# A change to a kernel

A Trainium2 kernel in Tile for eight cores. Each change is traced through the code before it is run; then its result is given, and at the end why.

## The inputs

From the reference program:

~~~python
kernel_name = 'mk_xattn_ffn_d1_seqx_r8_015368'
~~~

The reference program's inputs, by name, type and shape, before any split over the cores:

~~~text
x: bfloat16 [16, 256, 128]
ctx_768: bfloat16 [16, 64, 96]
L0_xattn_Wq: bfloat16 [128, 512]
L0_xattn_Wk: bfloat16 [96, 512]
L0_xattn_Wv: bfloat16 [96, 512]
L0_xattn_Wout: bfloat16 [512, 128]
L0_xattn_bout: bfloat16 [128]
L0_ffn_W_router: bfloat16 [128, 8]
L0_ffn_W_gate: bfloat16 [8, 128, 256]
L0_ffn_b_gate: bfloat16 [8, 256]
L0_ffn_W_up: bfloat16 [8, 128, 256]
L0_ffn_b_up: bfloat16 [8, 256]
L0_ffn_W_out: bfloat16 [8, 256, 128]
L0_ffn_b_out: bfloat16 [8, 128]
~~~

## The kernel

This version passes the check below.

~~~python
import concourse.bass as bass
import concourse.tile as tile
from concourse import mybir
F32 = mybir.dt.float32
F16 = mybir.dt.float16
BF16 = mybir.dt.bfloat16
ACT = mybir.ActivationFunctionType
ALU = mybir.AluOpType
AX = mybir.AxisListType
CORES = ("core_a", "core_b", "hbm")
NB = 2
NT = 4
D = 128
E = 8
def input_shard_spec():
    return {"x": (CORES, None, None), "ctx_768": (CORES, None, None)}
def kernel(tc, ins, outs):
    nc = tc.nc
    out = outs[0]
    x, ctx = ins["x"], ins["ctx_768"]
    with (
        tc.tile_pool(name="const", bufs=1) as cp,
        tc.tile_pool(name="work", bufs=1) as wp,
        tc.tile_pool(name="ps", bufs=7, space=bass.MemoryType.PSUM) as pp,
        tc.tile_pool(name="psy", bufs=1, space=bass.MemoryType.PSUM) as yp,
        nc.allow_low_precision("fp16 softmax weights"),
    ):
        def bank(dt=F32):
            return pp.tile([128, 512 if dt == F32 else 1024], dt, tag="bank", name="bank")
        ctx_s = cp.tile([128, 96], BF16, name="ctx_s")
        nc.sync.dma_start(out=ctx_s[:], in_=ctx[:, :, :].rearrange("b k c -> (b k) c"))
        wq_s = cp.tile([128, 512], BF16, name="wq_s")
        nc.scalar.dma_start(out=wq_s[:], in_=ins["L0_xattn_Wq"][:, :])
        wk_s = cp.tile([96, 512], BF16, name="wk_s")
        nc.sync.dma_start(out=wk_s[:], in_=ins["L0_xattn_Wk"][:, :])
        x_s = cp.tile([128, NT, D], BF16, name="x_s")
        nc.sync.dma_start(out=x_s[:].rearrange("p (b t) d -> p b t d", b=2),
                          in_=x[:, :, :].rearrange("b (p t) d -> p b t d", t=2))
        wv_s = cp.tile([96, 512], BF16, name="wv_s")
        nc.scalar.dma_start(out=wv_s[:], in_=ins["L0_xattn_Wv"][:, :])
        wo_s = cp.tile([128, 4, D], BF16, name="wo_s")
        nc.scalar.dma_start(out=wo_s[:], in_=ins["L0_xattn_Wout"][:, :].rearrange("(c p) d -> p c d", p=128))
        bo_s = cp.tile([128, D], BF16, name="bo_s")
        nc.sync.dma_start(out=bo_s[:], in_=ins["L0_xattn_bout"][:].partition_broadcast(128))
        raw, row0 = {}, {}
        for nm_, key in (("u", "up"), ("g", "gate")):
            w_, b_ = ins[f"L0_ffn_W_{key}"], ins[f"L0_ffn_b_{key}"]
            raw[nm_] = cp.tile([128, E, 256], BF16, name="raw" + nm_)
            row0[nm_] = cp.tile([128, E, 256], BF16, name="row0" + nm_)
            nc.vector.memset(row0[nm_][0:1, :, :], 0.0)
            nc.sync.dma_start(out=raw[nm_][1:128, :, :], in_=w_[:, 1:128, :].rearrange("e d m -> d e m"))
            nc.sync.dma_start(out=raw[nm_][0:1, :, :], in_=b_[:, :].unsqueeze(0))
            nc.sync.dma_start(out=row0[nm_][1:128, :, :], in_=w_[:, 0, :].partition_broadcast(127))
        wr_s = cp.tile([128, E], BF16, name="wr_s")
        nc.sync.dma_start(out=wr_s[:], in_=ins["L0_ffn_W_router"][:, :])
        wr0_s = cp.tile([128, E], BF16, name="wr0_s")
        nc.sync.dma_start(out=wr0_s[:], in_=ins["L0_ffn_W_router"][0, :].partition_broadcast(128))
        w2_s = cp.tile([128, E, 2, D], BF16, name="w2_s")
        nc.sync.dma_start(out=w2_s[:], in_=ins["L0_ffn_W_out"][:, :, :].rearrange("e (c p) d -> p e c d", p=128))
        b2_s = cp.tile([E, D], BF16, name="b2_s")
        nc.sync.dma_start(out=b2_s[:], in_=ins["L0_ffn_b_out"][:, :])
        idb = cp.tile([128, 128], BF16, name="idb")
        nc.vector.memset(idb[:], 1.0)
        nc.gpsimd.affine_select(out=idb[:], in_=idb[:], compare_op=ALU.is_equal, fill=0.0, base=0,
                                pattern=[[-1, 128]], channel_multiplier=1)
        ktbd = cp.tile([128, 4, 2, 128], F16, name="ktbd")
        nc.vector.memset(ktbd[:], 0.0)
        mhalf = cp.tile([128, NT], F32, name="mhalf")
        nc.gpsimd.memset(mhalf[:], -0.5)
        idh = cp.tile([128, 128], F16, name="idh")
        nc.vector.tensor_copy(idh[:], idb[:])
        vtbd = cp.tile([128, NB, 4, 2, 64], F16, name="vtbd")
        nc.gpsimd.memset(vtbd[:], 0.0)
        idf = cp.tile([128, 128], F32, name="idf")
        nc.gpsimd.tensor_copy(idf[:], idb[:])
        hsel = cp.tile([128, 32], F16, name="hsel")
        nc.gpsimd.memset(hsel[:], 0.0)
        nc.gpsimd.memset(hsel[0:64, 0:31:10], 1.0)
        nc.gpsimd.memset(hsel[64:128, 1:32:10], 1.0)
        wo_h = cp.tile([128, 4, D], F16, name="wo_h")
        nc.gpsimd.tensor_copy(wo_h[:], wo_s[:])
        ebase = cp.tile([128, NT, E], F32, name="ebase")
        nc.gpsimd.memset(ebase[:], 2.718281828459045)
        xn2 = cp.tile([128, NT, D], F32, name="xn2")
        nc.gpsimd.memset(xn2[:, :, 0:1], 1.0)
        wr_f = cp.tile([128, E], F32, name="wr_f")
        nc.gpsimd.tensor_sub(wr_f[:], wr_s[:], wr0_s[:])
        wgt = {}
        for nm_ in ("g", "u"):
            wgt[nm_] = cp.tile([128, E, 256], BF16, name="w" + nm_)
        for q in range(4):
            for nm_ in ("g", "u"):
                nc.gpsimd.tensor_sub(wgt[nm_][:, 2 * q:2 * q + 2, :].rearrange("p e m -> p (e m)"),
                                     raw[nm_][:, 2 * q:2 * q + 2, :].rearrange("p e m -> p (e m)"),
                                     row0[nm_][:, 2 * q:2 * q + 2, :].rearrange("p e m -> p (e m)"))
        mv = cp.tile([128, NT, 2], F32, name="mv")
        st1 = cp.tile([128, NT, 6], F32, name="st1")
        rs = cp.tile([128, NT], F32, name="rs")
        for i in range(NT):
            nc.vector.bn_stats(st1[:, i, :], x_s[:, i, :])
            nc.vector.bn_aggr(mv[:, i, :], st1[:, i, :])
        ve = cp.tile([128, NT], F32, name="ve")
        nc.gpsimd.tensor_scalar(ve[:], mv[:, :, 1], 1e-5, None, ALU.add)
        nc.gpsimd.tensor_tensor(rs[:], ve[:], mhalf[:], ALU.pow)
        pt = bank(BF16)
        nc.tensor.transpose(pt[0:96, 0:128], ctx_s[:], idb[:])
        ctxT = cp.tile([96, 128], BF16, name="ctxT")
        nc.vector.tensor_copy(ctxT[:], pt[0:96, 0:128])
        pq = bank(BF16)
        for c in range(4):
            nc.tensor.transpose(pq[:, c * 128:(c + 1) * 128], wq_s[:, c * 128:(c + 1) * 128], idb[:])
        wqT = cp.tile([128, 512], F16, name="wqT")
        nc.scalar.copy(wqT[:], pq[:, 0:512])
        pk = bank()
        for c in range(4):
            nc.tensor.matmul(pk[:, c * 128:(c + 1) * 128], wk_s[:, c * 128:(c + 1) * 128], ctxT[:])
        for j in range(2):
            eng = nc.vector.tensor_copy if j == 0 else nc.scalar.copy
            eng(ktbd[64 * j:64 * j + 64, :, j, :],
                pk[64 * j:64 * j + 64, :].rearrange("p (c n) -> p c n", c=4))
        xn = cp.tile([128, NT, D], F16, name="xn")
        px = bank(F16)
        for i in range(NT):
            nc.vector.tensor_scalar(xn[:, i, :], x_s[:, i, :], mv[:, i, 0:1], rs[:, i:i + 1],
                                    ALU.subtract, ALU.mult)
        g_s = cp.tile([128, NB, 8, 64], F16, name="g_s")
        for half in range(2):
            pg = bank()
            for cc in range(2):
                c = 2 * half + cc
                nc.tensor.matmul(pg[:, cc * 256:(cc + 1) * 256], wqT[:, c * 128:(c + 1) * 128],
                                 ktbd[:, c, :, :].rearrange("p j n -> p (j n)"))
            nc.scalar.activation(
                g_s[:, :, 4 * half:4 * half + 4, :].rearrange("p b h k -> p h b k"),
                pg[:].rearrange("p (h b k) -> p h b k", h=4, b=2), ACT.Copy, scale=0.125)
        for i in range(NT):
            nc.tensor.transpose(px[:, i * 128:(i + 1) * 128], xn[:, i, :], idh[:])
        xnT = cp.tile([128, NT, 128], F16, name="xnT")
        nc.vector.tensor_copy(xnT[:].rearrange("p t n -> p (t n)"), px[:, 0:512])
        y = yp.tile([128, NT, D], F32, name="y")
        x1h = cp.tile([128, NT, D], F16, name="x1h")
        nm, pT, rh, pTn = {}, {}, {}, {}
        vw = cp.tile([128, NB, 4, D], F16, name="vw")
        xn2T = cp.tile([128, NT, 128], BF16, name="xn2T")
        xf = cp.tile([128, NT, 128], F32, name="xf")
        mv2 = cp.tile([128, NT, 2], F32, name="mv2")
        st2 = cp.tile([128, NT, 6], F32, name="st2")
        rs2 = cp.tile([128, NT], F32, name="rs2")
        ve2 = cp.tile([128, NT], F32, name="ve2")
        def s_max(i):
            b = i // 2
            s = bank()
            nc.tensor.matmul(s[:], xnT[:, i, :], g_s[:, b, :, :].rearrange("p h k -> p (h k)"))
            nm[i] = cp.tile([128, 8], BF16, name=f"nm{i}")
            nc.vector.tensor_reduce(nm[i][:], s[:].rearrange("p (h k) -> p h k", h=8), AX.X, ALU.max, negate=True)
        def values():
            pv = bank()
            for c in range(4):
                nc.tensor.matmul(pv[:, c * 128:(c + 1) * 128], wv_s[:, c * 128:(c + 1) * 128], ctxT[:])
            for j in range(2):
                nc.scalar.copy(vtbd[64 * j:64 * j + 64, :, :, j, :].rearrange("p b c k -> p c b k"),
                               pv[64 * j:64 * j + 64, :].rearrange("p (c b k) -> p c b k", c=4, b=2))
        def values2(b):
            pw = bank()
            for c in range(4):
                nc.tensor.matmul(pw[:, c * 128:(c + 1) * 128],
                                 vtbd[:, b, c, :, :].rearrange("p j k -> p (j k)"), wo_h[:, c, :])
            nc.scalar.copy(vw[:, b, :, :].rearrange("p c d -> p (c d)"), pw[:])
        def st_exp(i):
            b = i // 2
            st = bank()
            for c in range(4):
                o = st[:, c * 128:(c + 1) * 128]
                nc.tensor.matmul(o, g_s[:, b, 2 * c:2 * c + 2, :].rearrange("p h k -> p (h k)"), xnT[:, i, :],
                                 start=(c == 0), stop=False)
            for c in range(4):
                o = st[:, c * 128:(c + 1) * 128]
                for j in range(2):
                    nc.tensor.matmul(o[64 * j:64 * j + 64, :], nm[i][:, 2 * c + j:2 * c + j + 1].to_broadcast([128, 64]),
                                     idb[:], start=False, stop=(c == 3))
            pT[i] = cp.tile([128, 4, 128], F16, name=f"pT{i}")
            nc.scalar.activation(pT[i][:].rearrange("p c n -> p (c n)"), st[:], ACT.Exp)
        def sums(i):
            psm = bank()
            for c in range(4):
                nc.tensor.matmul(psm[:, 0:8], pT[i][:, c, :], hsel[:, c * 8:(c + 1) * 8], start=(c == 0), stop=(c == 3))
            rh[i] = cp.tile([128, 8], F16, name=f"rh{i}")
            nc.vector.reciprocal(rh[i][:], psm[:, 0:8])
        def norm(i):
            rb = bank()
            for c in range(4):
                for j in range(2):
                    nc.tensor.matmul(rb[64 * j:64 * j + 64, c * 128:(c + 1) * 128],
                                     rh[i][:, 2 * c + j:2 * c + j + 1].to_broadcast([128, 64]), idh[:])
            pTn[i] = cp.tile([128, 4, 128], F16, name=f"pTn{i}")
            nc.vector.tensor_tensor(pTn[i][:].rearrange("p c n -> p (c n)"),
                                    pT[i][:].rearrange("p c n -> p (c n)"), rb[:], ALU.mult)
        def av(i):
            b = i // 2
            nc.tensor.matmul(y[:, i, :], idb[:], x_s[:, i, :], start=True, stop=False)
            nc.tensor.matmul(y[:, i, :], idb[:], bo_s[:], start=False, stop=False)
            for c in range(4):
                nc.tensor.matmul(y[:, i, :], pTn[i][:, c, :], vw[:, b, c, :], start=False, stop=(c == 3))
            nc.scalar.copy(x1h[:, i, :], y[:, i, :])
            nc.vector.bn_stats(st2[:, i, :], y[:, i, :])
            nc.vector.bn_aggr(mv2[:, i, :], st2[:, i, :])
            nc.gpsimd.tensor_scalar(ve2[:, i:i + 1], mv2[:, i, 1:2], 1e-5, None, ALU.add)
            nc.gpsimd.tensor_tensor(rs2[:, i:i + 1], ve2[:, i:i + 1], mhalf[:, 0:1], ALU.pow)
        def ln2(i):
            nc.vector.tensor_scalar(xn2[:, i, 1:128], y[:, i, 1:128], mv2[:, i, 0:1], rs2[:, i:i + 1],
                                    ALU.subtract, ALU.mult)
            p2 = bank()
            nc.tensor.transpose(p2[:, 0:128], xn2[:, i, :], idf[:])
            nc.scalar.copy(xn2T[:, i, :], p2[:, 0:128])
            nc.vector.tensor_copy(xf[:, i, :], p2[:, 0:128])
        stages = [s_max, st_exp, sums, norm, av, ln2]
        for step in range(len(stages) + NT - 1):
            if step == 1:
                values()
            if step == 2:
                values2(0)
                values2(1)
            for i in range(NT):
                k = step - i
                if 0 <= k < len(stages):
                    stages[k](i)
        pl = bank()
        for i in range(NT):
            nc.tensor.matmul(pl[:, i * 8:(i + 1) * 8], xf[:, i, :], wr_f[:])
        lg = cp.tile([128, NT, E], F32, name="lg")
        nc.vector.tensor_copy(lg[:].rearrange("p t e -> p (t e)"), pl[:, 0:NT * E])
        srt = cp.tile([128, NT, 8], F32, name="srt")
        for i in range(NT):
            nc.vector.max(srt[:, i, :], lg[:, i, :])
        dl = cp.tile([128, NT, E], F32, name="dl")
        nc.vector.tensor_tensor(dl[:], lg[:], srt[:, :, 0:1].to_broadcast([128, NT, E]), ALU.subtract)
        ex = cp.tile([128, NT, E], F32, name="ex")
        nc.gpsimd.tensor_tensor(ex[:], ebase[:], dl[:], ALU.pow)
        mk = cp.tile([128, NT, E], F32, name="mk")
        nc.vector.tensor_tensor(mk[:], lg[:], srt[:, :, 1:2].to_broadcast([128, NT, E]), ALU.is_ge)
        ws = cp.tile([128, NT, E], F32, name="ws")
        nc.vector.tensor_tensor(ws[:], mk[:], ex[:], ALU.mult)
        z = cp.tile([128, NT], F32, name="z")
        nc.vector.tensor_reduce(z[:], ex[:], AX.X, ALU.add)
        z2 = cp.tile([128, NT], F32, name="z2")
        nc.vector.tensor_reduce(z2[:], ws[:], AX.X, ALU.add)
        zz = cp.tile([128, NT], F32, name="zz")
        nc.vector.scalar_tensor_tensor(zz[:], z[:], 1e-8, z2[:], ALU.mult, ALU.add)
        rz = cp.tile([128, NT], F32, name="rz")
        nc.vector.reciprocal(rz[:], zz[:])
        wh = cp.tile([128, NT, E], F16, name="wh")
        nc.vector.tensor_tensor(wh[:], ws[:], rz[:].unsqueeze(2).to_broadcast([128, NT, E]), ALU.mult)
        pwt = bank(F16)
        for i in range(NT):
            nc.tensor.transpose(pwt[0:8, i * 128:(i + 1) * 128], wh[:, i, :], idh[:])
        weT = cp.tile([8, 512], BF16, name="weT")
        nc.scalar.copy(weT[:], pwt[0:8, 0:512])
        xall = xn2T[:].rearrange("p t n -> p (t n)")
        sg = {}
        yf = bank()
        nc.tensor.matmul(yf[:], idh[:], x1h[:].rearrange("p t d -> p (t d)"), start=True, stop=False)
        for e in range(E):
            sg[e] = cp.tile([128, 2, 512], BF16, name=f"sg{e}")
            for c in range(2):
                pg = bank()
                nc.tensor.matmul(pg[:], wgt["g"][:, e, c * 128:(c + 1) * 128], xall)
                nc.scalar.activation(sg[e][:, c, :], pg[:], ACT.Silu)
            wb = bank()
            for i in range(NT):
                nc.tensor.matmul(wb[:, i * 128:(i + 1) * 128], wh[:, i, e:e + 1].to_broadcast([128, 128]), idh[:],
                                 start=(i == 0), stop=(i == 3))
            xw = cp.tile([128, 512], BF16, name=f"xw{e}")
            nc.vector.tensor_tensor(xw[:], xall, wb[:], ALU.mult)
            h = cp.tile([128, 2, 512], BF16, name=f"h{e}")
            for c in range(2):
                pu = bank()
                nc.tensor.matmul(pu[:], wgt["u"][:, e, c * 128:(c + 1) * 128], xw[:])
                nc.vector.tensor_tensor(h[:, c, :], pu[:], sg[e][:, c, :], ALU.mult)
            for i in range(NT):
                if e == 0:
                    nc.tensor.matmul(yf[:, i * 128:(i + 1) * 128], weT[:, i * 128:(i + 1) * 128], b2_s[:], start=False, stop=False)
                for c in range(2):
                    nc.tensor.matmul(yf[:, i * 128:(i + 1) * 128], h[:, c, i * 128:(i + 1) * 128], w2_s[:, e, c, :],
                                     start=False, stop=(e == E - 1 and i == NT - 1 and c == 1))
        mine = cp.tile([128, NT, D], BF16, name="mine")
        nc.vector.tensor_copy(mine[:, 0:2, :].rearrange("p t d -> p (t d)"), yf[:, 0:256])
        nc.scalar.copy(mine[:, 2:4, :].rearrange("p t d -> p (t d)"), yf[:, 256:512])
        every = cp.tile([128, 8, 512], BF16, name="every")
        with tc.collective(replica_groups=[list(range(8))], shared_outs=[every[:]], sems=1) as cc:
            (recv,) = cc.sems
            inc = cc.remote_dma_broadcast_einops(every[:], mine[:].rearrange("p t d -> p (t d)"),
                                                 remote_sem=recv, repeat="R p f -> S p R f")
            cc.wait_inc(recv, inc, acquire=[every[:]])
        ov = out[:, :, :].rearrange("r (p t) d -> p r (t d)", t=2)
        src = every[:].rearrange("p r (b f) -> p (r b) f", b=2)
        for k, eng in enumerate((nc.sync, nc.scalar)):
            eng.dma_start(out=ov[:, 8 * k:8 * k + 8, :], in_=src[:, 8 * k:8 * k + 8, :])
~~~

## The check

Each version is built for the chip and then run in the instruction-level simulator with its race detector on. The run must end, and the outputs must be finite and agree with the reference within bounds. A version can fail by a data race, a semaphore race, a deadlock, NaN or inf, wrong values, a read of memory that it has not written, or a refusal by the build. The simulator fills memory that was never written with NaN and refuses most reads of bytes that still belong to an earlier tile. Tile gives a tile its slot at its first write; tiles of one tag take their slots in the order in which the code first writes them, while other ready work may be reordered; a deadlock over slots is found when the kernel is built.

## Change 1, to the kernel above

~~~diff
--- before.py
+++ after.py
@@ -21,40 +21,39 @@
     with (
         tc.tile_pool(name="const", bufs=1) as cp,
         tc.tile_pool(name="work", bufs=1) as wp,
-        tc.tile_pool(name="ps", bufs=7, space=bass.MemoryType.PSUM) as pp,
-        tc.tile_pool(name="psy", bufs=1, space=bass.MemoryType.PSUM) as yp,
+        tc.tile_pool(name="ps", bufs=8, space=bass.MemoryType.PSUM) as pp,
         nc.allow_low_precision("fp16 softmax weights"),
     ):
         def bank(dt=F32):
             return pp.tile([128, 512 if dt == F32 else 1024], dt, tag="bank", name="bank")
         ctx_s = cp.tile([128, 96], BF16, name="ctx_s")
         nc.sync.dma_start(out=ctx_s[:], in_=ctx[:, :, :].rearrange("b k c -> (b k) c"))
-        wq_s = cp.tile([128, 512], BF16, name="wq_s")
-        nc.scalar.dma_start(out=wq_s[:], in_=ins["L0_xattn_Wq"][:, :])
         wk_s = cp.tile([96, 512], BF16, name="wk_s")
-        nc.sync.dma_start(out=wk_s[:], in_=ins["L0_xattn_Wk"][:, :])
+        nc.scalar.dma_start(out=wk_s[:], in_=ins["L0_xattn_Wk"][:, :])
         x_s = cp.tile([128, NT, D], BF16, name="x_s")
         nc.sync.dma_start(out=x_s[:].rearrange("p (b t) d -> p b t d", b=2),
                           in_=x[:, :, :].rearrange("b (p t) d -> p b t d", t=2))
+        wq_s = cp.tile([128, 512], BF16, name="wq_s")
+        nc.scalar.dma_start(out=wq_s[:], in_=ins["L0_xattn_Wq"][:, :])
         wv_s = cp.tile([96, 512], BF16, name="wv_s")
-        nc.scalar.dma_start(out=wv_s[:], in_=ins["L0_xattn_Wv"][:, :])
+        nc.sync.dma_start(out=wv_s[:], in_=ins["L0_xattn_Wv"][:, :])
         wo_s = cp.tile([128, 4, D], BF16, name="wo_s")
-        nc.scalar.dma_start(out=wo_s[:], in_=ins["L0_xattn_Wout"][:, :].rearrange("(c p) d -> p c d", p=128))
-        bo_s = cp.tile([128, D], BF16, name="bo_s")
-        nc.sync.dma_start(out=bo_s[:], in_=ins["L0_xattn_bout"][:].partition_broadcast(128))
-        raw, row0 = {}, {}
-        for nm_, key in (("u", "up"), ("g", "gate")):
-            w_, b_ = ins[f"L0_ffn_W_{key}"], ins[f"L0_ffn_b_{key}"]
+        nc.sync.dma_start(out=wo_s[:], in_=ins["L0_xattn_Wout"][:, :].rearrange("(c p) d -> p c d", p=128))
+        raw, row0, wgt = {}, {}, {}
+        for nm_, key in (("g", "gate"), ("u", "up")):
+            w_ = ins[f"L0_ffn_W_{key}"]
             raw[nm_] = cp.tile([128, E, 256], BF16, name="raw" + nm_)
             row0[nm_] = cp.tile([128, E, 256], BF16, name="row0" + nm_)
-            nc.vector.memset(row0[nm_][0:1, :, :], 0.0)
-            nc.sync.dma_start(out=raw[nm_][1:128, :, :], in_=w_[:, 1:128, :].rearrange("e d m -> d e m"))
-            nc.sync.dma_start(out=raw[nm_][0:1, :, :], in_=b_[:, :].unsqueeze(0))
-            nc.sync.dma_start(out=row0[nm_][1:128, :, :], in_=w_[:, 0, :].partition_broadcast(127))
-        wr_s = cp.tile([128, E], BF16, name="wr_s")
-        nc.sync.dma_start(out=wr_s[:], in_=ins["L0_ffn_W_router"][:, :])
-        wr0_s = cp.tile([128, E], BF16, name="wr0_s")
-        nc.sync.dma_start(out=wr0_s[:], in_=ins["L0_ffn_W_router"][0, :].partition_broadcast(128))
+            wgt[nm_] = cp.tile([128, E, 256], BF16, name="w" + nm_)
+            nc.sync.dma_start(out=row0[nm_][:], in_=w_[:, 0, :].partition_broadcast(128))
+            nc.sync.dma_start(out=raw[nm_][:], in_=w_[:, :, :].rearrange("e d m -> d e m"))
+            if nm_ == "g":
+                bo_s = cp.tile([128, D], BF16, name="bo_s")
+                nc.sync.dma_start(out=bo_s[:], in_=ins["L0_xattn_bout"][:].partition_broadcast(128))
+                wr_s = cp.tile([128, E], BF16, name="wr_s")
+                nc.sync.dma_start(out=wr_s[:], in_=ins["L0_ffn_W_router"][:, :])
+                wr0_s = cp.tile([128, E], BF16, name="wr0_s")
+                nc.sync.dma_start(out=wr0_s[:], in_=ins["L0_ffn_W_router"][0, :].partition_broadcast(128))
         w2_s = cp.tile([128, E, 2, D], BF16, name="w2_s")
         nc.sync.dma_start(out=w2_s[:], in_=ins["L0_ffn_W_out"][:, :, :].rearrange("e (c p) d -> p e c d", p=128))
         b2_s = cp.tile([E, D], BF16, name="b2_s")
@@ -63,36 +62,22 @@
         nc.vector.memset(idb[:], 1.0)
         nc.gpsimd.affine_select(out=idb[:], in_=idb[:], compare_op=ALU.is_equal, fill=0.0, base=0,
                                 pattern=[[-1, 128]], channel_multiplier=1)
-        ktbd = cp.tile([128, 4, 2, 128], F16, name="ktbd")
-        nc.vector.memset(ktbd[:], 0.0)
         mhalf = cp.tile([128, NT], F32, name="mhalf")
-        nc.gpsimd.memset(mhalf[:], -0.5)
+        nc.vector.memset(mhalf[:], -0.5)
+        hsel = cp.tile([128, 32], F16, name="hsel")
+        nc.vector.memset(hsel[:], 0.0)
+        nc.vector.memset(hsel[0:64, 0:31:10], 1.0)
+        nc.vector.memset(hsel[64:128, 1:32:10], 1.0)
+        xn2 = cp.tile([128, NT, D], F32, name="xn2")
+        nc.vector.memset(xn2[:, :, 0:1], 1.0)
         idh = cp.tile([128, 128], F16, name="idh")
         nc.vector.tensor_copy(idh[:], idb[:])
-        vtbd = cp.tile([128, NB, 4, 2, 64], F16, name="vtbd")
-        nc.gpsimd.memset(vtbd[:], 0.0)
         idf = cp.tile([128, 128], F32, name="idf")
-        nc.gpsimd.tensor_copy(idf[:], idb[:])
-        hsel = cp.tile([128, 32], F16, name="hsel")
-        nc.gpsimd.memset(hsel[:], 0.0)
-        nc.gpsimd.memset(hsel[0:64, 0:31:10], 1.0)
-        nc.gpsimd.memset(hsel[64:128, 1:32:10], 1.0)
+        nc.vector.tensor_copy(idf[:], idb[:])
         wo_h = cp.tile([128, 4, D], F16, name="wo_h")
         nc.gpsimd.tensor_copy(wo_h[:], wo_s[:])
-        ebase = cp.tile([128, NT, E], F32, name="ebase")
-        nc.gpsimd.memset(ebase[:], 2.718281828459045)
-        xn2 = cp.tile([128, NT, D], F32, name="xn2")
-        nc.gpsimd.memset(xn2[:, :, 0:1], 1.0)
         wr_f = cp.tile([128, E], F32, name="wr_f")
         nc.gpsimd.tensor_sub(wr_f[:], wr_s[:], wr0_s[:])
-        wgt = {}
-        for nm_ in ("g", "u"):
-            wgt[nm_] = cp.tile([128, E, 256], BF16, name="w" + nm_)
-        for q in range(4):
-            for nm_ in ("g", "u"):
-                nc.gpsimd.tensor_sub(wgt[nm_][:, 2 * q:2 * q + 2, :].rearrange("p e m -> p (e m)"),
-                                     raw[nm_][:, 2 * q:2 * q + 2, :].rearrange("p e m -> p (e m)"),
-                                     row0[nm_][:, 2 * q:2 * q + 2, :].rearrange("p e m -> p (e m)"))
         mv = cp.tile([128, NT, 2], F32, name="mv")
         st1 = cp.tile([128, NT, 6], F32, name="st1")
         rs = cp.tile([128, NT], F32, name="rs")
@@ -100,45 +85,58 @@
             nc.vector.bn_stats(st1[:, i, :], x_s[:, i, :])
             nc.vector.bn_aggr(mv[:, i, :], st1[:, i, :])
         ve = cp.tile([128, NT], F32, name="ve")
-        nc.gpsimd.tensor_scalar(ve[:], mv[:, :, 1], 1e-5, None, ALU.add)
-        nc.gpsimd.tensor_tensor(rs[:], ve[:], mhalf[:], ALU.pow)
+        for b in range(NB):
+            q = slice(2 * b, 2 * b + 2)
+            nc.gpsimd.tensor_scalar(ve[:, q], mv[:, q, 1], 1e-5, None, ALU.add)
+            nc.gpsimd.tensor_tensor(rs[:, q], ve[:, q], mhalf[:, 0:2], ALU.pow)
         pt = bank(BF16)
         nc.tensor.transpose(pt[0:96, 0:128], ctx_s[:], idb[:])
         ctxT = cp.tile([96, 128], BF16, name="ctxT")
         nc.vector.tensor_copy(ctxT[:], pt[0:96, 0:128])
-        pq = bank(BF16)
-        for c in range(4):
-            nc.tensor.transpose(pq[:, c * 128:(c + 1) * 128], wq_s[:, c * 128:(c + 1) * 128], idb[:])
-        wqT = cp.tile([128, 512], F16, name="wqT")
-        nc.scalar.copy(wqT[:], pq[:, 0:512])
-        pk = bank()
-        for c in range(4):
-            nc.tensor.matmul(pk[:, c * 128:(c + 1) * 128], wk_s[:, c * 128:(c + 1) * 128], ctxT[:])
-        for j in range(2):
-            eng = nc.vector.tensor_copy if j == 0 else nc.scalar.copy
-            eng(ktbd[64 * j:64 * j + 64, :, j, :],
-                pk[64 * j:64 * j + 64, :].rearrange("p (c n) -> p c n", c=4))
-        xn = cp.tile([128, NT, D], F16, name="xn")
-        px = bank(F16)
-        for i in range(NT):
-            nc.vector.tensor_scalar(xn[:, i, :], x_s[:, i, :], mv[:, i, 0:1], rs[:, i:i + 1],
-                                    ALU.subtract, ALU.mult)
+        kT = cp.tile([128, 4, 128], F16, name="kT")
+        for half in range(2):
+            pk = bank()
+            for cc in range(2):
+                c = 2 * half + cc
+                nc.tensor.matmul(pk[:, cc * 128:(cc + 1) * 128], wk_s[:, c * 128:(c + 1) * 128], ctxT[:])
+            eng = nc.vector.tensor_copy if half == 0 else nc.scalar.copy
+            eng(kT[:, 2 * half:2 * half + 2, :].rearrange("p c n -> p (c n)"), pk[:, 0:256])
+        wqT = cp.tile([128, 4, 128], F16, name="wqT")
+        for half in range(2):
+            pq = bank(BF16)
+            for cc in range(2):
+                c = 2 * half + cc
+                nc.tensor.transpose(pq[:, cc * 128:(cc + 1) * 128], wq_s[:, c * 128:(c + 1) * 128], idb[:])
+            eng = nc.vector.tensor_copy if half == 0 else nc.scalar.copy
+            eng(wqT[:, 2 * half:2 * half + 2, :].rearrange("p c n -> p (c n)"), pq[:, 0:256])
         g_s = cp.tile([128, NB, 8, 64], F16, name="g_s")
         for half in range(2):
             pg = bank()
-            for cc in range(2):
-                c = 2 * half + cc
-                nc.tensor.matmul(pg[:, cc * 256:(cc + 1) * 256], wqT[:, c * 128:(c + 1) * 128],
-                                 ktbd[:, c, :, :].rearrange("p j n -> p (j n)"))
-            nc.scalar.activation(
-                g_s[:, :, 4 * half:4 * half + 4, :].rearrange("p b h k -> p h b k"),
-                pg[:].rearrange("p (h b k) -> p h b k", h=4, b=2), ACT.Copy, scale=0.125)
-        for i in range(NT):
-            nc.tensor.transpose(px[:, i * 128:(i + 1) * 128], xn[:, i, :], idh[:])
+            for hh in range(4):
+                c, j = 2 * half + hh // 2, hh % 2
+                nc.tensor.matmul(pg[:, hh * 128:(hh + 1) * 128], wqT[64 * j:64 * j + 64, c, :],
+                                 kT[64 * j:64 * j + 64, c, :])
+            o = g_s[:, :, 4 * half:4 * half + 4, :].rearrange("p b h k -> p h b k")
+            i_ = pg[:].rearrange("p (h b k) -> p h b k", h=4, b=2)
+            if half == 0:
+                nc.scalar.activation(o, i_, ACT.Copy, scale=0.125)
+            else:
+                nc.vector.tensor_scalar(o, i_, 0.125, None, ALU.mult)
+        xn = cp.tile([128, NT, D], F16, name="xn")
         xnT = cp.tile([128, NT, 128], F16, name="xnT")
-        nc.vector.tensor_copy(xnT[:].rearrange("p t n -> p (t n)"), px[:, 0:512])
-        y = yp.tile([128, NT, D], F32, name="y")
+        for b in range(NB):
+            px = bank(F16)
+            for t in range(2):
+                i = 2 * b + t
+                nc.vector.tensor_scalar(xn[:, i, :], x_s[:, i, :], mv[:, i, 0:1], rs[:, i:i + 1],
+                                        ALU.subtract, ALU.mult)
+                nc.tensor.transpose(px[:, t * 128:(t + 1) * 128], xn[:, i, :], idh[:])
+            nc.scalar.copy(xnT[:, 2 * b:2 * b + 2, :].rearrange("p t n -> p (t n)"), px[:, 0:256])
         x1h = cp.tile([128, NT, D], F16, name="x1h")
+        for nm_, key in (("g", "gate"), ("u", "up")):
+            for e in range(E):
+                nc.gpsimd.tensor_sub(wgt[nm_][:, e, :], raw[nm_][:, e, :], row0[nm_][:, e, :])
+            nc.sync.dma_start(out=wgt[nm_][0:1, :, :], in_=ins[f"L0_ffn_b_{key}"][:, :].unsqueeze(0))
         nm, pT, rh, pTn = {}, {}, {}, {}
         vw = cp.tile([128, NB, 4, D], F16, name="vw")
         xn2T = cp.tile([128, NT, 128], BF16, name="xn2T")
@@ -153,18 +151,18 @@
             nc.tensor.matmul(s[:], xnT[:, i, :], g_s[:, b, :, :].rearrange("p h k -> p (h k)"))
             nm[i] = cp.tile([128, 8], BF16, name=f"nm{i}")
             nc.vector.tensor_reduce(nm[i][:], s[:].rearrange("p (h k) -> p h k", h=8), AX.X, ALU.max, negate=True)
+        vT = cp.tile([128, 4, 128], F16, name="vT")
         def values():
             pv = bank()
             for c in range(4):
                 nc.tensor.matmul(pv[:, c * 128:(c + 1) * 128], wv_s[:, c * 128:(c + 1) * 128], ctxT[:])
-            for j in range(2):
-                nc.scalar.copy(vtbd[64 * j:64 * j + 64, :, :, j, :].rearrange("p b c k -> p c b k"),
-                               pv[64 * j:64 * j + 64, :].rearrange("p (c b k) -> p c b k", c=4, b=2))
+            nc.scalar.copy(vT[:].rearrange("p c n -> p (c n)"), pv[:])
         def values2(b):
             pw = bank()
             for c in range(4):
-                nc.tensor.matmul(pw[:, c * 128:(c + 1) * 128],
-                                 vtbd[:, b, c, :, :].rearrange("p j k -> p (j k)"), wo_h[:, c, :])
+                for j in range(2):
+                    nc.tensor.matmul(pw[64 * j:64 * j + 64, c * 128:(c + 1) * 128],
+                                     vT[64 * j:64 * j + 64, c, b * 64:(b + 1) * 64], wo_h[64 * j:64 * j + 64, c, :])
             nc.scalar.copy(vw[:, b, :, :].rearrange("p c d -> p (c d)"), pw[:])
         def st_exp(i):
             b = i // 2
@@ -195,24 +193,30 @@
             pTn[i] = cp.tile([128, 4, 128], F16, name=f"pTn{i}")
             nc.vector.tensor_tensor(pTn[i][:].rearrange("p c n -> p (c n)"),
                                     pT[i][:].rearrange("p c n -> p (c n)"), rb[:], ALU.mult)
+        yb = {}
+        nmr = cp.tile([128, NT], F32, name="nmr")
         def av(i):
             b = i // 2
-            nc.tensor.matmul(y[:, i, :], idb[:], x_s[:, i, :], start=True, stop=False)
-            nc.tensor.matmul(y[:, i, :], idb[:], bo_s[:], start=False, stop=False)
-            for c in range(4):
-                nc.tensor.matmul(y[:, i, :], pTn[i][:, c, :], vw[:, b, c, :], start=False, stop=(c == 3))
-            nc.scalar.copy(x1h[:, i, :], y[:, i, :])
-            nc.vector.bn_stats(st2[:, i, :], y[:, i, :])
+            yb[i] = y = bank()
+            y = y[:, 0:128]
+            nc.tensor.matmul(y, idb[:], x_s[:, i, :], start=True, stop=False)
+            nc.tensor.matmul(y, idb[:], bo_s[:], start=False, stop=False)
+            for c in range(4):
+                nc.tensor.matmul(y, pTn[i][:, c, :], vw[:, b, c, :], start=False, stop=(c == 3))
+            nc.vector.bn_stats(st2[:, i, :], y)
             nc.vector.bn_aggr(mv2[:, i, :], st2[:, i, :])
             nc.gpsimd.tensor_scalar(ve2[:, i:i + 1], mv2[:, i, 1:2], 1e-5, None, ALU.add)
             nc.gpsimd.tensor_tensor(rs2[:, i:i + 1], ve2[:, i:i + 1], mhalf[:, 0:1], ALU.pow)
+            nc.vector.scalar_tensor_tensor(nmr[:, i:i + 1], mv2[:, i, 0:1], -1.0, rs2[:, i:i + 1], ALU.mult, ALU.mult)
         def ln2(i):
-            nc.vector.tensor_scalar(xn2[:, i, 1:128], y[:, i, 1:128], mv2[:, i, 0:1], rs2[:, i:i + 1],
-                                    ALU.subtract, ALU.mult)
+            y = yb[i]
+            nc.scalar.activation(xn2[:, i, 1:128], y[:, 1:128], ACT.Identity, scale=rs2[:, i:i + 1],
+                                 bias=nmr[:, i:i + 1])
             p2 = bank()
             nc.tensor.transpose(p2[:, 0:128], xn2[:, i, :], idf[:])
-            nc.scalar.copy(xn2T[:, i, :], p2[:, 0:128])
-            nc.vector.tensor_copy(xf[:, i, :], p2[:, 0:128])
+            nc.scalar.copy(x1h[:, i, :], y[:, 0:128])
+            nc.scalar.copy(xf[:, i, :], p2[:, 0:128])
+            nc.vector.tensor_copy(xn2T[:, i, :], xf[:, i, :])
         stages = [s_max, st_exp, sums, norm, av, ln2]
         for step in range(len(stages) + NT - 1):
             if step == 1:
@@ -235,7 +239,7 @@
         dl = cp.tile([128, NT, E], F32, name="dl")
         nc.vector.tensor_tensor(dl[:], lg[:], srt[:, :, 0:1].to_broadcast([128, NT, E]), ALU.subtract)
         ex = cp.tile([128, NT, E], F32, name="ex")
-        nc.gpsimd.tensor_tensor(ex[:], ebase[:], dl[:], ALU.pow)
+        last_exp = nc.scalar.activation(ex[:], dl[:], ACT.Exp).ins
         mk = cp.tile([128, NT, E], F32, name="mk")
         nc.vector.tensor_tensor(mk[:], lg[:], srt[:, :, 1:2].to_broadcast([128, NT, E]), ALU.is_ge)
         ws = cp.tile([128, NT, E], F32, name="ws")
@@ -256,32 +260,56 @@
         weT = cp.tile([8, 512], BF16, name="weT")
         nc.scalar.copy(weT[:], pwt[0:8, 0:512])
         xall = xn2T[:].rearrange("p t n -> p (t n)")
-        sg = {}
         yf = bank()
         nc.tensor.matmul(yf[:], idh[:], x1h[:].rearrange("p t d -> p (t d)"), start=True, stop=False)
-        for e in range(E):
+        wbd = cp.tile([128, E, 512], BF16, name="wbd")
+        for e in range(1, E):
+            nc.sync.dma_start(out=wbd[:, e, :], in_=weT[e:e + 1, :].unsqueeze(1).to_broadcast([1, 128, 512]))
+        sg, xw, h = {}, {}, {}
+        def gate(e):
             sg[e] = cp.tile([128, 2, 512], BF16, name=f"sg{e}")
             for c in range(2):
                 pg = bank()
                 nc.tensor.matmul(pg[:], wgt["g"][:, e, c * 128:(c + 1) * 128], xall)
-                nc.scalar.activation(sg[e][:, c, :], pg[:], ACT.Silu)
-            wb = bank()
-            for i in range(NT):
-                nc.tensor.matmul(wb[:, i * 128:(i + 1) * 128], wh[:, i, e:e + 1].to_broadcast([128, 128]), idh[:],
-                                 start=(i == 0), stop=(i == 3))
-            xw = cp.tile([128, 512], BF16, name=f"xw{e}")
-            nc.vector.tensor_tensor(xw[:], xall, wb[:], ALU.mult)
-            h = cp.tile([128, 2, 512], BF16, name=f"h{e}")
+                a = nc.scalar.activation(sg[e][:, c, :], pg[:], ACT.Silu).ins
+                if e == 0:
+                    tc.add_manual_dep(a, last_exp.name, mybir.DependencyInfo(
+                        mybir.DependencyClass.NoSync, mybir.DependencyReason.DATA), reason="one table switch")
+        def scaled(e):
+            xw[e] = cp.tile([128, 512], BF16, name=f"xw{e}")
+            if e == 0:
+                wb = bank()
+                for i in range(NT):
+                    nc.tensor.matmul(wb[:, i * 128:(i + 1) * 128], wh[:, i, e:e + 1].to_broadcast([128, 128]), idh[:])
+                nc.vector.tensor_tensor(xw[e][:], xall, wb[:], ALU.mult)
+            else:
+                nc.vector.tensor_tensor(xw[e][:], xall, wbd[:, e, :], ALU.mult)
+        def up(e):
+            h[e] = cp.tile([128, 2, 512], BF16, name=f"h{e}")
             for c in range(2):
                 pu = bank()
-                nc.tensor.matmul(pu[:], wgt["u"][:, e, c * 128:(c + 1) * 128], xw[:])
-                nc.vector.tensor_tensor(h[:, c, :], pu[:], sg[e][:, c, :], ALU.mult)
+                nc.tensor.matmul(pu[:], wgt["u"][:, e, c * 128:(c + 1) * 128], xw[e][:])
+                nc.vector.tensor_tensor(h[e][:, c, :], pu[:], sg[e][:, c, :], ALU.mult)
+        def down(e):
             for i in range(NT):
+                o = yf[:, i * 128:(i + 1) * 128]
                 if e == 0:
-                    nc.tensor.matmul(yf[:, i * 128:(i + 1) * 128], weT[:, i * 128:(i + 1) * 128], b2_s[:], start=False, stop=False)
+                    nc.tensor.matmul(o, weT[:, i * 128:(i + 1) * 128], b2_s[:], start=False, stop=False)
                 for c in range(2):
-                    nc.tensor.matmul(yf[:, i * 128:(i + 1) * 128], h[:, c, i * 128:(i + 1) * 128], w2_s[:, e, c, :],
+                    nc.tensor.matmul(o, h[e][:, c, i * 128:(i + 1) * 128], w2_s[:, e, c, :],
                                      start=False, stop=(e == E - 1 and i == NT - 1 and c == 1))
+        gate(0)
+        gate(1)
+        scaled(0)
+        for e in range(E):
+            if e + 2 < E:
+                gate(e + 2)
+            if e + 1 < E:
+                scaled(e + 1)
+            up(e)
+            if e > 0:
+                down(e - 1)
+        down(E - 1)
         mine = cp.tile([128, NT, D], BF16, name="mine")
         nc.vector.tensor_copy(mine[:, 0:2, :].rearrange("p t d -> p (t d)"), yf[:, 0:256])
         nc.scalar.copy(mine[:, 2:4, :].rearrange("p t d -> p (t d)"), yf[:, 256:512])
~~~

### Trace

1. Hunks in order.
 - Pools: `psy` goes and `ps` takes `bufs=8`. Loads are reordered between the sync and scalar queues, `row0` covers all 128 partitions, and `raw` takes row 0 of the weights.
 - Constants: `ktbd`, `vtbd` and `ebase` go; several memsets move to VectorE.
 - Layer norm 1 runs per batch through `ve[:, q]` and `rs[:, q]`.
 - Keys: full `kT`, with `wqT` as `[128, 4, 128]`; `pk` and `pq` split by half; scores operand `pg` built from 64-row operands.
 - `xn`/`px`/`xnT` per batch; `wgt` per expert, then a bias DMA to row 0.
 - Values: `vT` and 64-row products into `pw`.
 - `av`/`ln2`: `yb[i]` in the bank tag, `nmr`, ScalarE normalisation.
 - Router: `ACT.Exp`. FFN: `wbd` by DMA, functions `gate`, `scaled`, `up`, `down`, one manual dependency.

2. Does the pool still fit PSUM? Each `bank` tile is 512 F32 or 1024 two-byte elements, 2 KiB, one bank. Eight slots are 8 × 2 KiB = 16 KiB, exactly the partition.

3. Are the weights right without the row-0 special case? `row0[nm_][:]` holds w[e,0,:] in all partitions and `raw` holds w[e,d,:]. The difference is 0 in partition 0 and w[d]-w[0] elsewhere. The DMA to `wgt[nm_][0:1, :, :]` then puts the bias there. It overlaps the eight `tensor_sub` writes to the same tile, so Tile orders it behind them; the matmuls traced later read after it. `xn2[:, :, 0:1]` is 1.0, so row 0 acts as the bias as before.

4. Do the moved constants have writers before readers? `mhalf`, `hsel`, `xn2` column 0, `idh` and `idf` are written by VectorE above their readers. `idb` is finished by `affine_select` before `idh` and `idf` read it. `ve[:, 0:2]` and `ve[:, 2:4]` are both written before the matching `rs` slices.

5. Is `kT` the same data as `ktbd` without the zeros? For half 0, `pk[:, 0:256]` holds chunks 0 and 1, copied to `kT[:, 0:2, :]`; half 1 fills 2 and 3. `wqT` follows the same split. Chunk c carries head 2c in partitions 0-63 and head 2c+1 in 64-127. The values are complete before use.

6. The scores operand, by hand. The lines are
 `c, j = 2 * half + hh // 2, hh % 2` and `nc.tensor.matmul(pg[:, hh * 128:(hh + 1) * 128], wqT[64 * j:64 * j + 64, c, :], kT[64 * j:64 * j + 64, c, :])`.
 Half 0: hh=0 gives c=0, j=0, SBUF partitions 0-63, output columns 0-127. hh=1 gives c=0, j=1, partitions 64-127, columns 128-255. hh=2 gives c=1, j=0, columns 256-383; hh=3 gives c=1, j=1, columns 384-511. Half 1 repeats this with c=2 and 3 in another `pg`. Head 4·half+hh lands at column hh·128, which agrees with the `(h b k)` view. Contraction over 64 rows equals the former block-diagonal product, so the arithmetic agrees.

7. What orders hh=0 against hh=1 on the array? Both `pg` slices are one 2 KiB bank, and M=128 means both write all four quadrants. Their operands start at partitions 0 and 64, so they sit in different row tiles. The Trainium skill's TensorE page says that matmuls in distinct row groups run concurrently, starting about 4 ns apart. Its PSUM page says that different row tiles cannot access one bank at the same time, that software must synchronise them, and that 4 or more columns per matmul raise the collision error. Here each matmul writes 128 columns.

8. Does something between them close this? Both are TensorE instructions, to disjoint columns of one tile. Tile gives two TensorE instructions queue order only, and that is named as insufficient across row tiles into one bank. The operands of hh=0 and hh=1 come from the same `wqT` and `kT` chunk, ready together, so no semaphore wait on another engine stands between the two. No line separates them, and the pattern recurs for hh=2 and 3 and in half 1. The old code avoided it: `ktbd[:, c, :, :]` was contracted over all 128 partitions with zeros, one row tile only. Finding: two unsynchronised PSUM writes in one bank and quadrant.

9. `values2` has the same trait. `pw[64 * j:64 * j + 64, ...]` takes `vT[64 * j:64 * j + 64, ...]`, so j=0 is row tile 0 to quadrants 0-1 and j=1 is row tile 64 to quadrants 2-3. The bank is shared and the row tiles differ, although the quadrants do not overlap. The measured collisions concern the same quadrant, while the quoted vendor rule forbids the bank; this is weaker than step 7, and later.

10. Slots of `yb`. `av(0)` runs at step 4 and `ln2(0)` at step 5; at step 5 the order is ln2(0), av(1), norm(2), sums(3). At most two `y` banks live together with short-lived tiles, below eight. `yf` then stays live while `gate`, `scaled` and `up` take the other seven, each freed by one ScalarE or VectorE read. No cycle appears.

11. `ln2` computes rs2·y + nmr with nmr = mean·(-1)·rs2, which is (y-mean)·rs2. `x1h` is copied from `y` before `yf` reads it, and `xf` before `xn2T` copies it. `dl` is at most 0, so Exp is finite.

12. `wbd[:, e, :]` is loaded for e=1 to 7 from row e of `weT`, repeated 128 times by a zero step; e=0 uses `wb`. All eight rows of `weT` are written first. The source is spelled `[1, 128, 512]` against `[128, 512]`, equal in count; whether the builder wants equal shapes is not printed. The manual dependency goes from a later Silu to the earlier Exp, so it follows program order. `down(e-1)` follows `up(e)`, and all of `yf` accumulates after the single `start=True`.

13. Weighing. The values hold together, and no slot cycle or unwritten read was found. The first fault met is the row-tile pair in `pg`, present on every schedule because the two matmuls are neighbours on the TensorE queue. `values2` comes after it, and the DMA shape is only a doubt. The forecast is a PSUM bank conflict reported as a race.

Verdict before the run: it fails with a data race (chance of passing: 22 in 100).

### Result

The version failed with a data race.

~~~text
concourse.bass_interp.WorkerRaceCondition: Worker process crashed during simulation: 1 (exit code 1), 2 (exit code 1), 3 (exit code 1), 4 (exit code 1), 5 (exit code 1), 6 (exit code 1), 7 (exit code 1), 8 (exit code 1)
Worker 1 raised bass_rust.PsumBankConflict: PSUM bank conflict (core 0): PE WRITE(bank_193) and the earlier PE WRITE(bank_193) both use PSUM bank 4, partitions 0-31, and nothing orders them: the earlier instruction is PE instruction #20 and engine PE is only synchronized with PE instructions through #14. PSUM collision: two Tensor Engine matmuls from different row tiles (stationary operands at SBUF partitions 0 and 64, tiling mode 64x128) write the same PSUM bank quadrant (partitions 0-127 and 0-127) without ordering. The PE array runs different row tiles of one tiling mode concurrently; on tr [cut]
Prior Instruction I-194 :  PE Matmult out=[dt.float32@bank_193_set:[[512, 128], [1, 128]]] in=[dt.float16@kT_174_set:[[512, 64], [1, 128]], dt.float16@wqT_183_set:[[512, 64], [1, 128]]] start_tensor_calc=True stop_tensor_calc=True tile_size=(64, 128) tile_position=(0, 0) ldweights=False  layer=timed_kernel
Current Instruction I-195 :  PE Matmult out=[dt.float32@bank_193_set+128:[[512, 128], [1, 128]]] in=[dt.float16@kT_174_set+32768:[[512, 64], [1, 128]], dt.float16@wqT_183_set+32768:[[512, 64], [1, 128]]] start_tensor_calc=True stop_tensor_calc=True tile_size=(64, 128) tile_position=(64, 0) ldweights=False  layer=timed_kernel
Prior Instruction Traceback:
File "kernel.py", line 117, in kernel
nc.tensor.matmul(pg[:, hh * 128:(hh + 1) * 128], wqT[64 * j:64 * j + 64, c, :],
Current Instruction Traceback:
File "kernel.py", line 1
~~~

## Trying a fix

Step 7 found it: I-194 (PE #20, row 0) and I-195 (row 64) write `bank_193`, bank 4; PE is synchronized only through #14. The message is cut. Each row tile needs its own bank, indexed by `j`; `values2`, step 9, is split likewise.

~~~diff
--- before.py
+++ after.py
@@ -111,13 +111,13 @@
             eng(wqT[:, 2 * half:2 * half + 2, :].rearrange("p c n -> p (c n)"), pq[:, 0:256])
         g_s = cp.tile([128, NB, 8, 64], F16, name="g_s")
-        for half in range(2):
-            pg = bank()
-            for hh in range(4):
-                c, j = 2 * half + hh // 2, hh % 2
-                nc.tensor.matmul(pg[:, hh * 128:(hh + 1) * 128], wqT[64 * j:64 * j + 64, c, :],
+        pgs = [bank(), bank()]
+        for c in range(4):
+            for j in range(2):
+                nc.tensor.matmul(pgs[j][:, c * 128:(c + 1) * 128], wqT[64 * j:64 * j + 64, c, :],
                                  kT[64 * j:64 * j + 64, c, :])
-            o = g_s[:, :, 4 * half:4 * half + 4, :].rearrange("p b h k -> p h b k")
-            i_ = pg[:].rearrange("p (h b k) -> p h b k", h=4, b=2)
-            if half == 0:
+        for j in range(2):
+            o = g_s[:, :, j:7 + j:2, :].rearrange("p b h k -> p h b k")
+            i_ = pgs[j][:].rearrange("p (h b k) -> p h b k", h=4, b=2)
+            if j == 0:
                 nc.scalar.activation(o, i_, ACT.Copy, scale=0.125)
             else:
@@ -159,10 +159,12 @@
             nc.scalar.copy(vT[:].rearrange("p c n -> p (c n)"), pv[:])
         def values2(b):
-            pw = bank()
+            pw = [bank(), bank()]
             for c in range(4):
                 for j in range(2):
-                    nc.tensor.matmul(pw[64 * j:64 * j + 64, c * 128:(c + 1) * 128],
+                    nc.tensor.matmul(pw[j][64 * j:64 * j + 64, c * 128:(c + 1) * 128],
                                      vT[64 * j:64 * j + 64, c, b * 64:(b + 1) * 64], wo_h[64 * j:64 * j + 64, c, :])
-            nc.scalar.copy(vw[:, b, :, :].rearrange("p c d -> p (c d)"), pw[:])
+            for j in range(2):
+                nc.scalar.copy(vw[64 * j:64 * j + 64, b, :, :].rearrange("p c d -> p (c d)"),
+                               pw[j][64 * j:64 * j + 64, :])
         def st_exp(i):
             b = i // 2
~~~

Each bank now receives one row tile only, and a slot passes on after its reader. Heads 2c+j come from column c·128 of bank j, and the stepped slice selects exactly four heads, so the values agree. `values2` takes two slots per call, four in all, each freed by one ScalarE copy, within eight. Remaining risks are the stepped slice under `rearrange` and a later fault hidden by the first, such as the broadcast source of `wbd`. A pass is more likely. Chance of passing: 77 in 100.

The patched version passed the check.

The pass confirms that one bank per row tile cures the reported fault while keeping the 64-row products; the patched version was not run on a chip. Each `pgs` bank now needs both halves of `kT` and `wqT` before its reader can run. The `values2` hunk adds a bank and a ScalarE copy per call. Its need is not proven.

## Why change 1 failed

The rule is the PSUM page's in the Trainium skill: different row tiles must not write one bank at the same time, and software has to order them. Queue order does not, and disjoint columns do not help. Before the change `ktbd` protected these lines: its zeros let one full 128-row matmul serve both heads. A chip would be harmed: that page measured error 1004 at four or more fp32 columns, and here there are 128.

The trace in hindsight. Steps 6 to 8 decided it and hold: 64-row operands at partitions 0 and 64, M=128, one bank, no wait between them.

The weaker case of step 9 is gone from the patched version, whose two row tiles write separate `pw` banks. Whether sharing one was a fault stays open: the vendor's rule names the whole bank, while the measured collisions share a quadrant, and those writes went to quadrants 0-1 and 2-3.

The pass also settles step 12's doubt for the build and simulator: the `[1, 128, 512]` source was accepted.

To carry over. When a zero-padded 128-row matmul is split into 64-row matmuls, check the start partitions of the operands against the output banks: two row tiles of one tiling mode writing one bank quadrant need an ordering, or separate banks or quadrants, even at disjoint columns.
